# A change to a kernel

A Trainium2 kernel in Tile for eight cores. Each change is traced through the code before it is run; then its result is given, and at the end why.

## The inputs

From the reference program:

~~~python
kernel_name = 'mk_adaln_ffn_d2_seqx_r4_bd82c9'
~~~

The reference program's inputs, by name, type and shape, before any split over the cores:

~~~text
x: bfloat16 [64, 64, 1024]
cond_128: bfloat16 [64, 128]
fside_S_0: bfloat16 [64]
L0_cond_weight: bfloat16 [64, 16, 9]
L0_cond_c_weight: bfloat16 [64, 128]
L0_ffn_W_base: bfloat16 [1024, 1024]
L0_ffn_b_base: bfloat16 [1024]
L0_ffn_W_router: bfloat16 [8, 1024]
L0_ffn_lora_A: bfloat16 [8, 16, 1024]
L0_ffn_lora_B: bfloat16 [8, 1024, 16]
L1_cond_W0: bfloat16 [128, 128]
L1_cond_b0: bfloat16 [128]
L1_cond_W1: bfloat16 [128, 128]
L1_cond_b1: bfloat16 [128]
L1_cond_W2: bfloat16 [128, 8]
L1_cond_b2: bfloat16 [8]
L1_cond_weight: bfloat16 [8, 64, 64, 1]
L1_cond_bias_k: bfloat16 [8, 64]
L1_ffn_W_base: bfloat16 [1024, 1024]
L1_ffn_b_base: bfloat16 [1024]
L1_ffn_W_gate: bfloat16 [8, 1024]
L1_ffn_W_thr: bfloat16 [1024]
L1_ffn_b_thr: bfloat16 [1]
L1_ffn_A_w: bfloat16 [8, 16, 1024]
L1_ffn_B_w: bfloat16 [8, 1024, 16]
~~~

## The kernel

This version passes the check below. Lines that stand in the diff are not repeated here, as marked.

~~~python
from concourse import mybir
import concourse.bass as bass
from contextlib import ExitStack
from concourse.libnrt import PhysicalAddress, get_dma_mask_from_physical, logical_to_physical_core_id
BF = mybir.dt.bfloat16
F32 = mybir.dt.float32
ALU = mybir.AluOpType
ACTF = mybir.ActivationFunctionType
AX = mybir.AxisListType
ALL = ("core_a", "core_b", "hbm")
P = 128
NS = 8
C = 64
# ... lines 14 to 19 stand in the diff
BIG = 3.0e38
CHUNKS = [(q, h * 512, 512) for q in range(2) for h in range(2)] + [(2, 0, 512), (2, 512, 256), (2, 768, 256)]
CHUNKS += [(3, h * 256, 256) for h in range(4)]
def input_shard_spec():
# ... lines 24 to 32 stand in the diff
        "L1_ffn_W_thr": (ALL,),
        "L1_ffn_A_w": (None, None, ALL),
        "L1_ffn_B_w": (None, ALL, None),
    }
def kernel(tc, ins, outs):
    nc = tc.nc
    out = outs[0]
    groups = [list(range(8))]
    x = ins["x"]
# ... lines 42 to 62 stand in the diff
        pad(0)
        zero = cp.tile([P, 256], BF, name="zero")
        nc.vector.memset(zero[:], 0.0)
        junk = cp.tile([P, 1], F32, name="junk")
        nc.scalar.activation(junk[:], zero[:, 0:1], ACTF.Gelu)
        def warm(n):
# ... lines 69 to 93 stand in the diff
            nc.gpsimd.affine_select(
                out=kmask[:], in_=kmask[:], compare_op=ALU.is_ge, fill=0.0, base=0,
                pattern=[[-8, 8]], channel_multiplier=1,
            )
            nc.gpsimd.affine_select(
# ... lines 99 to 116 stand in the diff
        wc0 = cp.tile([P, P], BF, name="wc0")
        wc1 = cp.tile([P, P], BF, name="wc1")
        wc2 = cp.tile([P, 8], BF, name="wc2")
        bc0 = cp.tile([P, 1], BF, name="bc0")
        bc1 = cp.tile([P, 1], BF, name="bc1")
        b2b = cp.tile([P, 8], BF, name="b2b")
        wk = cp.tile([P, 4, C], BF, name="wk")
# ... lines 124 to 324 stand in the diff
            nc.scalar.copy(attT[:], tat[:])
        def aggb_2():
            pab = pm.tile([P, NS * C], F32, name="mm")
            nc.tensor.matmul(pab[:], lhsT=attT[:], rhs=bkd[:].rearrange("p n o -> p (n o)"), start=True, stop=True)
            nc.scalar.copy(aggb[:], pab[:])
        prod = cp.tile([P, 4, C, 8], F32, name="prod")
        aggw = cp.tile([P, 4, C], F32, name="aggw")
        aggd = cp.tile([P, 4, 2, C], BF, name="aggd")
        def agg_prod(eng, q):
            eng.tensor_tensor(
                prod[:, q], wkT[:].rearrange("p k o -> p o k"),
                attP[:, q].unsqueeze(1).to_broadcast([P, C, 8]), op=ALU.mult,
            )
        def agg_sum(q):
            nc.vector.reduce_sum(aggw[:, q], prod[:, q], axis=AX.X)
            nc.vector.tensor_copy(aggd[0:C, q, 0, :], aggw[0:C, q])
            nc.vector.tensor_copy(aggd[C:P, q, 1, :], aggw[C:P, q])
# ... lines 342 to 361 stand in the diff
                nc.vector.tensor_scalar(nmx[:], m8[:, 0:1], -1.0, None, op0=ALU.mult)
                nc.scalar.activation(ex[:], lt, ACTF.Exp, bias=nmx[:])
                nc.vector.memset(m8[:, 2:8], BIG)
                mr = sp.tile([P, 8], F32, name="mr")
                nc.vector.match_replace(mr[:], m8[:], lt, BIG)
                nc.vector.scalar_tensor_tensor(
                    w[:], mr[:], BIG, ex[:], op0=ALU.is_ge, op1=ALU.mult, accum_out=ws[:]
                )
            else:
                es = sp.tile([P, 1], F32, name="es")
                ez = sp.tile([P, 1], F32, name="ez")
                nc.scalar.activation(ez[:], hp[:, P + 8:P + 9], ACTF.Exp, bias=nbth[:], scale=-1.0)
                nc.vector.reduce_max(nmx[:], lt, axis=AX.X, negate=True)
                nc.scalar.activation(ex[:], lt, ACTF.Exp, bias=nmx[:], accum_out=es[:])
                nc.vector.tensor_scalar(ez[:], ez[:], 1.0, 8.0, op0=ALU.add, op1=ALU.mult)
                nc.vector.reciprocal(ez[:], ez[:])
                between()
                nc.vector.tensor_tensor(es[:], es[:], ez[:], op=ALU.mult)
                nc.vector.scalar_tensor_tensor(
                    w[:], ex[:], es[:], zf8[:], op0=ALU.subtract, op1=ALU.max, accum_out=ws[:]
                )
                nc.vector.scalar_tensor_tensor(ws[:], ws[:], 0.0, ws[:], op0=ALU.is_equal, op1=ALU.add)
            rs = sp.tile([P, 1], F32, name="rs")
# ... lines 385 to 391 stand in the diff
        class Ffn:
            def __init__(self, layer, yt, pieces, evict):
                self.layer, self.yt, self.pieces, self.evict = layer, yt, pieces, evict
                self.accs = {}
            def down(self):
                self.hp = lora_a(self.layer, self.yt)
            def gate(self, *between):
                self.hw = gates(self.layer, self.hp, *between)
            def base(self, i, lo=0, hi=KB):
# ... lines 401 to 410 stand in the diff
                self.hT = sp.tile([P, P], BF, name="hT")
                nc.scalar.mul(self.hT[:], ht[:], 2.0)
# ... lines 413 to 420 stand in the diff
        x1 = [cp.tile([P, L], BF, name=f"x1_{q}") for q in range(4)]
# ... lines 422 to 432 stand in the diff
        def mix(q, lo=0, hi=KB, n=4):
            for k0 in range(lo, hi, n):
                pcv = pm.tile([P, 4, P], F32, name="mm")
                for b in range(n):
                    nc.tensor.matmul(
                        pcv[:, b, :], lhsT=x1[q][:, (k0 + b) * P:(k0 + b + 1) * P],
                        rhs=aggd[:, q].rearrange("p d o -> p (d o)"), start=True, stop=True,
                    )
                nc.vector.tensor_tensor(
                    y0[q][:, k0:k0 + n, :], pcv[:, 0:n, :],
                    aggb[:, q * P:(q + 1) * P].unsqueeze(1).to_broadcast([P, n, P]), op=ALU.add,
                )
        def layer1(q):
            def evict(acc, c0, n):
                for i, (cq, d0, m) in enumerate(CHUNKS):
                    if cq == q and c0 <= d0 < c0 + n:
# ... lines 449 to 462 stand in the diff
                mix(mixed)
# ... lines 464 to 470 stand in the diff
            f.finish(0)
            if nxt:
                nxt.down()
# ... lines 474 to 550 stand in the diff
            return logical_to_physical_core_id(chip + rank, arm.node_id_4, trn_type="TRN2")
        for arm in tc.SwitchCoreId([mybir.EngineType.Pool, mybir.EngineType.SP], n=256):
            me = arm.logical % 8
            root = phys(0, arm)
            if me == 0:
                cc.wait_entry_barrier(synchronizes=[land[0][:]])
                total = sum(get_dma_mask_from_physical(phys(r, arm), root).bit_count() for r in range(1, 8))
                for i, (q, c0, n) in enumerate(CHUNKS):
                    cc.wait_inc(cc.sems[i], total, acquire=[land[i][:]])
                    nc.sync.dma_start(out=outv[q, :, :, c0:c0 + n], in_=land[i][:])
            else:
                to = PhysicalAddress.from_phys(root, node_id=arm.node_id_4)
                mask = get_dma_mask_from_physical(phys(me, arm), root)
                for i in range(nch):
                    cc.remote_dma(
                        land[i][:, me, :], land[i][:, 0, :], remote_sem=cc.sems[i],
                        pid=to.pnc, routing_id=to.rid, dma_engine_mask=mask,
                    )
~~~

## The check

Each version is built for the chip and then run in the instruction-level simulator with its race detector on. The run must end, and the outputs must be finite and agree with the reference within bounds. A version can fail by a data race, a semaphore race, a deadlock, NaN or inf, wrong values, a read of memory that it has not written, or a refusal by the build. The simulator fills memory that was never written with NaN and refuses most reads of bytes that still belong to an earlier tile. Tile gives a tile its slot at its first write; tiles of one tag take their slots in the order in which the code first writes them, while other ready work may be reordered; a deadlock over slots is found when the kernel is built. The race detector takes semaphore waits and drains, with what follows from them, as order. Queue order serves between TensorE's matmuls and transposes, except in the row-tile case below; on another engine it does not order a compute instruction's write after an earlier compute instruction's read, whatever the distance. It also counts as data races, when nothing orders them, two engines on one PSUM bank and 32-partition quadrant, reads included; two matmuls from different row tiles of one tiling mode into one bank and quadrant; and two Pool instructions in which different Q7 cores both read or both write the same 16 partitions, the cores being counted from each operand's start partition. A wait on an engine's compute instruction covers its earlier compute instructions. Most reads of SBUF or PSUM bytes last written under another tensor's name are refused, padding included.

## Change 1, to the kernel above

~~~diff
--- before.py
+++ after.py
@@ -14,6 +14,9 @@
 L = 1024
 KB = 8
 XW = 1032
+NA = 17
+ND0 = KB * NA + L + P
+CUT0 = [0, KB * NA + 2 * P, KB * NA + 5 * P, ND0]
 PA = 652
 PB = 640
 GO = 140
@@ -24,9 +27,9 @@
     return {
         "x": (ALL, None, None),
         "cond_128": (ALL, None),
-        "L0_ffn_W_base": (None, ALL),
-        "L0_ffn_W_router": (None, ALL),
-        "L0_ffn_lora_A": (None, None, ALL),
+        "L0_ffn_W_base": (ALL, None),
+        "L0_ffn_W_router": (ALL, None),
+        "L0_ffn_lora_A": (ALL, None, None),
         "L0_ffn_lora_B": (None, ALL, None),
         "L1_ffn_W_base": (None, ALL),
         "L1_ffn_W_gate": (None, ALL),
@@ -42,21 +45,22 @@
     with (
         tc.sbuf_pool(name="const", bufs=1) as cp,
         tc.sbuf_pool(name="small", bufs=4) as sp,
-        tc.psum_pool(name="pm", bufs=5) as pm,
-        tc.psum_pool(name="ph", bufs=2) as ph,
+        tc.psum_pool(name="pm", bufs=6) as pm,
+        tc.psum_pool(name="ph", bufs=1) as ph,
         tc.psum_pool(name="pt", bufs=1) as pt,
         ExitStack() as stack,
     ):
-        wta = [cp.tile([P, KB, PA], BF, name=f"wta{i}") for i in range(2)]
-        wtb = [cp.tile([P, KB, PB], BF, name=f"wtb{i}") for i in range(2)]
+        w0 = [cp.tile([P, 8, b - a], BF, name=f"w0_{a}") for a, b in zip(CUT0, CUT0[1:])]
+        wta = cp.tile([P, KB, PA], BF, name="wta")
+        wtb = cp.tile([P, KB, PB], BF, name="wtb")
         land = [cp.tile([P, 8, n], BF, name=f"land{i}") for i, (_, _, n) in enumerate(CHUNKS)]
         nch = len(CHUNKS)
         cc = stack.enter_context(tc.collective(
-            replica_groups=groups, shared_outs=[*(t[:] for t in wta + wtb + land)], sems=nch + 4,
+            replica_groups=groups, shared_outs=[*(t[:] for t in w0 + [wta, wtb] + land)], sems=nch + 5,
         ))
         order = stack.enter_context(tc.manual_schedule())
         xx = [cp.tile([P, 2, XW], BF, name=f"xx{q}") for q in range(4)]
-        xs = [(xx[n // 2], n % 2) for n in range(NS)]
+        xr = cp.tile([P, 4, L], BF, name="xr")
         def pad(q):
             nc.vector.memset(xx[q][:, :, 0:4], 0.0)
             nc.vector.memset(xx[q][:, :, 1026:XW], 0.0)
@@ -69,25 +73,16 @@
             pw = ph.tile([P, 512], F32, name="h")
             for _ in range(n):
                 nc.tensor.matmul(pw[:, 0:256], lhsT=zero[:, 0:P], rhs=zero[:], start=True, stop=True)
-        warm(13)
-        for q in range(1, 4):
-            pad(q)
-        gmask = cp.tile([C, 4], BF, name="gmask")
-        nc.gpsimd.memset(gmask[:], 1.0)
-        nc.gpsimd.affine_select(
-            out=gmask[:], in_=gmask[:], compare_op=ALU.is_ge, fill=0.0, base=0,
-            pattern=[[-16, 4]], channel_multiplier=1,
-        )
-        nc.gpsimd.affine_select(
-            out=gmask[:], in_=gmask[:], compare_op=ALU.is_ge, fill=0.0, base=15,
-            pattern=[[16, 4]], channel_multiplier=-1,
-        )
+        warm(10)
+        pad(1)
         ident = cp.tile([P, P], BF, name="ident")
         nc.gpsimd.memset(ident[:], 1.0)
         nc.gpsimd.affine_select(
             out=ident[:], in_=ident[:], compare_op=ALU.is_equal, fill=0.0, base=0,
             pattern=[[-1, P]], channel_multiplier=1,
         )
+        ones = cp.tile([1, P], BF, name="ones")
+        nc.vector.memset(ones[:], 1.0)
         kmask = cp.tile([P, 8], BF, name="kmask")
         def build_kmask():
             nc.gpsimd.memset(kmask[:], 1.0)
@@ -99,18 +94,19 @@
                 out=kmask[:], in_=kmask[:], compare_op=ALU.is_ge, fill=0.0, base=7,
                 pattern=[[8, 8]], channel_multiplier=-1,
             )
-        def load_x(eng, q, up, s=slice(0, 2)):
-            lo, o = (C, 3) if up else (0, 4)
+        def load_x(eng, q, z):
             eng.dma_start(
-                out=xx[q][lo:lo + C, s, o:o + L], in_=x[2 * q + s.start:2 * q + s.stop].rearrange("n c l -> c n l")
-            )
-        def shift_x(copy, q):
-            copy(xx[q][C:P, :, 3:3 + L], xx[q][0:C, :, 4:4 + L])
+                out=xx[q][z:P:2, :, 4 - z:4 - z + L], in_=x[2 * q:2 * q + 2].rearrange("n c l -> c n l")
+            )
+        def load_r(q):
+            nc.sync.dma_start(out=xr[:, q, :], in_=x[2 * q:2 * q + 2].rearrange("n c l -> (n c) l"))
         cwn = cp.tile([C, 16, 9], BF, name="cwn")
-        wn = [cp.tile([P, 8, P], BF, name=f"wn{i}") for i in range(2)]
-        an = [cp.tile([P, P], BF, name=f"an{i}") for i in range(2)]
+        wn0 = cp.tile([P, L], BF, name="wn0")
+        an0 = cp.tile([NA, L], BF, name="an0")
+        wn1 = cp.tile([P, 8, P], BF, name="wn1")
+        an1 = cp.tile([P, P], BF, name="an1")
+        rn1 = cp.tile([9, P], BF, name="rn1")
         bn = [cp.tile([P, 8, 16], BF, name=f"bn{i}") for i in range(2)]
-        rn = [cp.tile([8 + i, P], BF, name=f"rn{i}") for i in range(2)]
         condn = cp.tile([NS, P], BF, name="condn")
         ccwn = cp.tile([C, P], BF, name="ccwn")
         fsb = cp.tile([P, C], BF, name="fsb")
@@ -124,201 +120,213 @@
         bk = cp.tile([P, C], BF, name="bk")
         nc.vector.memset(bk[:], 0.0)
         bth = cp.tile([P, 1], BF, name="bth")
+        brow = cp.tile([1, 2, L], BF, name="brow")
         bb = [cp.tile([P, L], BF, name=f"bb{i}") for i in range(2)]
-        nc.sync.dma_start(out=cwn[:], in_=ins["L0_cond_weight"][:, :, :])
-        load_x(nc.scalar, 0, True, slice(0, 1))
-        load_x(nc.sync, 0, False, slice(0, 1))
-        load_x(nc.scalar, 0, True, slice(1, 2))
-        load_x(nc.sync, 0, False, slice(1, 2))
-        nc.scalar.dma_start(out=wn[0][:], in_=ins["L0_ffn_W_base"].rearrange("(p b) d -> p b d", b=8))
-        load_x(nc.sync, 1, False)
-        load_x(nc.scalar, 1, True)
-        nc.sync.dma_start(out=an[0][:], in_=ins["L0_ffn_lora_A"].rearrange("e r d -> (e r) d"))
-        nc.scalar.dma_start(out=rn[0][:], in_=ins["L0_ffn_W_router"][:, :])
-        load_x(nc.sync, 2, False)
-        load_x(nc.sync, 3, False)
+        nc.sync.dma_start(out=wn0[:], in_=ins["L0_ffn_W_base"][:, :])
+        nc.scalar.dma_start(out=an0[0:16, :], in_=ins["L0_ffn_lora_A"].rearrange("e r d -> (e r) d"))
+        nc.sync.dma_start(out=an0[16:17, :], in_=ins["L0_ffn_W_router"][:, :])
+        nc.scalar.dma_start(out=cwn[:], in_=ins["L0_cond_weight"][:, :, :])
+        load_x(nc.sync, 0, 0)
+        load_x(nc.scalar, 0, 1)
+        load_x(nc.sync, 1, 0)
+        load_x(nc.sync, 1, 1)
         nc.sync.dma_start(out=bn[0][:], in_=ins["L0_ffn_lora_B"].rearrange("e o r -> o e r"))
-        wrep = cp.tile([C, 10, 4, 16], BF, name="wrep")
-        nc.vector.memset(wrep[:, 9], 0.0)
-        def fill_wrep(eng, k0, k1):
-            n = k1 - k0
-            eng.tensor_tensor(
-                wrep[:, k0:k1], cwn[:, :, k0:k1].rearrange("c i k -> c k i").unsqueeze(2).to_broadcast([C, n, 4, 16]),
-                gmask[:].unsqueeze(1).unsqueeze(3).to_broadcast([C, n, 4, 16]), op=ALU.mult,
-            )
-        fill_wrep(nc.vector, 0, 6)
-        fill_wrep(nc.gpsimd, 6, 9)
         nc.gpsimd.dma_start(out=condn[:], in_=ins["cond_128"][:, :])
         nc.gpsimd.dma_start(out=ccwn[:], in_=ins["L0_cond_c_weight"][:, :])
         nc.gpsimd.dma_start(out=fsb[:], in_=ins["fside_S_0"][:].partition_broadcast(P))
         nc.gpsimd.dma_start(out=wc0[:], in_=ins["L1_cond_W0"][:, :])
         nc.gpsimd.dma_start(out=bc0[:], in_=ins["L1_cond_b0"][:].rearrange("(p a) -> p a", a=1))
-        nc.gpsimd.dma_start(out=wc1[:], in_=ins["L1_cond_W1"][:, :])
-        nc.gpsimd.dma_start(out=bc1[:], in_=ins["L1_cond_b1"][:].rearrange("(p a) -> p a", a=1))
-        nc.gpsimd.dma_start(out=wc2[:], in_=ins["L1_cond_W2"][:, :])
-        nc.sync.dma_start(out=b2b[:], in_=ins["L1_cond_b2"][:].partition_broadcast(P))
-        nc.sync.dma_start(
-            out=wk[:], in_=ins["L1_cond_weight"].rearrange("(a k) o i z -> (k o) a (i z)", k=2)
-        )
-        nc.sync.dma_start(out=bk[0:8, :], in_=ins["L1_cond_bias_k"][:, :])
-        nc.sync.dma_start(out=bth[:], in_=ins["L1_ffn_b_thr"][:].partition_broadcast(P))
-        pay = [cp.tile([P, PA + PB], BF, name=f"pay{i}") for i in range(2)]
-        for i in range(2):
-            nc.vector.memset(pay[i][:, P + 8 + i:GO], 0.0)
-        def shard_w(i):
+        def gather(j, dst, src):
+            sem = cc.sems[nch + j]
+            inc = cc.remote_dma_broadcast_einops(dst[:], src, remote_sem=sem, repeat="R p f -> S p R f")
+            cc.wait_inc(sem, inc, acquire=[dst[:]])
+        pay0 = cp.tile([P, ND0], BF, name="pay0")
+        pay1 = cp.tile([P, PA + PB], BF, name="pay1")
+        nc.vector.memset(pay1[:, P + 9:GO], 0.0)
+        def gather0(j):
+            gather(j, w0[j], pay0[:, CUT0[j]:CUT0[j + 1]])
+        def strided(t, kb):
+            o = kb // 4 * 512 + 3 - kb % 4
+            return t[:, o:o + 509:4]
+        def shard_w0(kbs, copy):
+            tw = pm.tile([P, 8, P], BF, name="mm")
+            n = len(kbs)
+            for j, kb in enumerate(kbs):
+                nc.tensor.transpose(tw[:, j, :], strided(wn0, kb), ident[:])
+            o = KB * NA + kbs[0] * P
+            copy(pay0[:, o:o + n * P], tw[:, 0:n, :].rearrange("p a b -> p (a b)"))
+        def shard_a0():
+            ta = pt.tile([P, KB, NA + 1], BF, name="t")
+            for kb in range(KB):
+                nc.tensor.transpose(ta[:, kb, 0:NA], strided(an0, kb), ident[0:NA, 0:NA])
+            nc.vector.tensor_copy(pay0[:, 0:KB * NA].rearrange("p (k a) -> p k a", a=NA), ta[:, :, 0:NA])
+        def shard_b(i, dst):
+            tb = pt.tile([P, P], BF, name="t")
+            nc.tensor.transpose(tb[:], bn[i][:].rearrange("o e r -> o (e r)"), ident[:])
+            nc.vector.tensor_copy(dst, tb[:])
+        def shard_w1():
             tw = pm.tile([P, 8, P], BF, name="mm")
             for b in range(8):
-                nc.tensor.transpose(tw[:, b, :], wn[i][:, b, :], ident[:])
-            return tw
-        def shard_w_out(i, tw):
+                nc.tensor.transpose(tw[:, b, :], wn1[:, b, :], ident[:])
             for h in range(2):
                 c = GO + 512 * h
-                dst = pay[i][:, c:c + 512].rearrange("d (p b) -> d b p", b=8)
+                dst = pay1[:, c:c + 512].rearrange("d (p b) -> d b p", b=8)
                 nc.scalar.copy(dst, tw[:, :, 64 * h:64 * h + 64])
-        def shard_a(i):
-            nr = 8 + i
+        def shard_a1():
             ta = pt.tile([P, P + 16], BF, name="t")
-            nc.tensor.transpose(ta[:, 0:P], an[i][:], ident[:])
-            nc.tensor.transpose(ta[:, P:P + nr], rn[i][:], ident[0:nr, 0:nr])
-            nc.vector.tensor_copy(pay[i][:, 0:P + nr], ta[:, 0:P + nr])
-        def shard_b(i):
-            tb = pt.tile([P, P], BF, name="t")
-            nc.tensor.transpose(tb[:], bn[i][:].rearrange("o e r -> o (e r)"), ident[:])
-            nc.vector.tensor_copy(pay[i][:, PA + 512:PA + PB], tb[:])
-        def gather(i, part):
-            dst = (wta, wtb)[part][i]
-            src = pay[i][:, 0:PA] if part == 0 else pay[i][:, PA:PA + PB]
-            sem = cc.sems[nch + 2 * i + part]
-            inc = cc.remote_dma_broadcast_einops(dst[:], src, remote_sem=sem, repeat="R p f -> S p R f")
-            cc.wait_inc(sem, inc, acquire=[dst[:]])
-        tcw = pt.tile([P, 5, C], BF, name="t")
-        for m in range(5):
-            nc.tensor.transpose(
-                tcw[:, m, :], wrep[:, 2 * m:2 * m + 2].rearrange("c k g i -> c (k g i)"), ident[0:C, 0:C]
-            )
-        cw = cp.tile([P, 5, C], BF, name="cw")
-        nc.vector.tensor_copy(cw[:], tcw[:])
-        y0 = [cp.tile([P, KB, P], BF, name=f"y0_{q}") for q in range(4)]
+            nc.tensor.transpose(ta[:, 0:P], an1[:], ident[:])
+            nc.tensor.transpose(ta[:, P:P + 9], rn1[:], ident[0:9, 0:9])
+            nc.vector.tensor_copy(pay1[:, 0:P + 9], ta[:, 0:P + 9])
+        cwd = cp.tile([C, 10, 16, 2], BF, name="cwd")
+        nc.vector.memset(cwd[:], 0.0)
+        cw = cp.tile([P, 14, 16], BF, name="cw")
+        nc.vector.memset(cw[:], 0.0)
+        shard_w0([0, 1], nc.vector.tensor_copy)
+        shard_a0()
+        shard_w0([2, 3, 4], nc.scalar.copy)
+        shard_w0([5, 6, 7], nc.scalar.copy)
+        gather0(0)
+        for z in range(2):
+            nc.vector.tensor_copy(cwd[:, 1 - z:10 - z, :, z], cwn[:].rearrange("c i k -> c k i"))
+        gather0(1)
+        warm(2)
+        tcw = ph.tile([P, 10, 16], F32, name="h")
+        for a in range(10):
+            for g in range(4):
+                nc.tensor.matmul(
+                    tcw[32 * g:32 * g + 32, a, :], lhsT=cwd[:, a].rearrange("c i z -> c (i z)"),
+                    rhs=ident[0:C, 16 * g:16 * g + 16], start=True, stop=True,
+                )
+        nc.vector.tensor_copy(cw[:, 2:12, :], tcw[:])
         sbc = cp.tile([P, NS * C], F32, name="sbc")
-        def conv(q, hb):
-            pcv = pm.tile([P, 4, P], F32, name="mm")
-            for s, b in ((s, b) for s in range(2) for b in range(4)):
-                kb = hb * 4 + b
-                t, j = xs[2 * q + s]
-                if True:
-                    for m in range(5):
-                        o = kb * P + 2 * m
-                        nc.tensor.matmul(
-                            pcv[:, b, s * C:(s + 1) * C], lhsT=t[:, j, o:o + P], rhs=cw[:, m, :],
-                            start=(m == 0), stop=(m == 4),
-                        )
-            return pcv
-        def conv_out(q, hb, pcv):
-            nc.vector.tensor_tensor(
-                y0[q][:, hb * 4:hb * 4 + 4, :], pcv[:],
-                sbc[:, q * P:(q + 1) * P].unsqueeze(1).to_broadcast([P, 4, P]), op=ALU.add,
-            )
-        warm(2)
-        c00 = conv(0, 0)
-        shard_w_out(0, shard_w(0))
-        c01 = conv(0, 1)
-        tct = ph.tile([P, 80], BF, name="h")
+        tct = pt.tile([P, 80], BF, name="t")
         nc.tensor.transpose(tct[:, 0:8], condn[:], ident[0:8, 0:8])
         nc.tensor.transpose(tct[:, 8:72], ccwn[:], ident[0:C, 0:C])
         ct = cp.tile([P, 72], BF, name="ct")
         nc.vector.tensor_copy(ct[:], tct[:, 0:72])
         condT, ccwT = ct[:, 0:8], ct[:, 8:72]
-        shift_x(nc.vector.tensor_copy, 2)
-        c10 = conv(1, 0)
-        shard_a(0)
-        gather(0, 0)
         ps = ph.tile([P, NS, C], F32, name="h")
         for n in range(NS):
             nc.tensor.matmul(ps[:, n, :], lhsT=ct[:, n:n + 1].to_broadcast([P, P]), rhs=ccwT, start=True, stop=True)
         nc.vector.tensor_tensor(
             sbc[:].rearrange("p (n c) -> p n c", c=C), ps[:], fsb[:].unsqueeze(1).to_broadcast([P, NS, C]), op=ALU.add
         )
-        conv_out(0, 0, c00)
-        conv_out(0, 1, c01)
-        conv_out(1, 0, c10)
-        nc.gpsimd.dma_start(out=bb[0][:], in_=ins["L0_ffn_b_base"][:].partition_broadcast(P))
-        nc.gpsimd.dma_start(out=wn[1][:], in_=ins["L1_ffn_W_base"].rearrange("(p b) d -> p b d", b=8))
-        nc.gpsimd.dma_start(out=an[1][:], in_=ins["L1_ffn_A_w"].rearrange("e r d -> (e r) d"))
-        nc.gpsimd.dma_start(out=rn[1][0:8, :], in_=ins["L1_ffn_W_gate"][:, :])
-        nc.gpsimd.dma_start(out=rn[1][8:9, :], in_=ins["L1_ffn_W_thr"][:].rearrange("(a c) -> a c", a=1))
+        y0 = [cp.tile([P, KB, P], BF, name=f"y0_{q}") for q in range(4)]
+        def conv(q):
+            pcv = [pm.tile([P, 2, 2, C], F32, name="mm") for _ in range(4)]
+            for s in range(2):
+                for h in range(2):
+                    for m in range(6):
+                        o = 512 * h + 2 * m
+                        for g in range(4):
+                            r = slice(32 * g, 32 * g + 32)
+                            nc.tensor.matmul(
+                                pcv[g][:, s, h, :], lhsT=xx[q][r, s, o:o + 509:4],
+                                rhs=cw[r, 2 * m:2 * m + 4, :].rearrange("p f c -> p (f c)"),
+                                start=(m == 0), stop=(m == 5),
+                            )
+            bias = sbc[:, q * P:(q + 1) * P].rearrange("p (s g c) -> p s g c", s=2, g=4)
+            dst = y0[q][:].rearrange("p k (s g c) -> p s k g c", s=2, g=4)
+            for g in range(4):
+                nc.vector.tensor_tensor(
+                    dst[:, :, :, g, :], pcv[g][:].rearrange("p s h (f c) -> p s (h f) c", c=16),
+                    bias[:, :, g, :].unsqueeze(2).to_broadcast([P, 2, KB, 16]), op=ALU.add,
+                )
+        conv(0)
+        conv(1)
+        shard_b(0, pay0[:, ND0 - P:ND0])
+        nc.gpsimd.dma_start(out=wc1[:], in_=ins["L1_cond_W1"][:, :])
+        nc.gpsimd.dma_start(out=bc1[:], in_=ins["L1_cond_b1"][:].rearrange("(p a) -> p a", a=1))
+        gather0(2)
+        pad(2)
+        pad(3)
+        load_r(0)
+        load_r(1)
+        load_x(nc.sync, 2, 0)
+        load_x(nc.sync, 2, 1)
+        nc.sync.dma_start(out=wn1[:], in_=ins["L1_ffn_W_base"].rearrange("(p b) d -> p b d", b=8))
+        nc.sync.dma_start(out=an1[:], in_=ins["L1_ffn_A_w"].rearrange("e r d -> (e r) d"))
+        nc.sync.dma_start(out=rn1[0:8, :], in_=ins["L1_ffn_W_gate"][:, :])
+        nc.sync.dma_start(out=rn1[8:9, :], in_=ins["L1_ffn_W_thr"][:].rearrange("(a c) -> a c", a=1))
+        nc.sync.dma_start(out=bn[1][:], in_=ins["L1_ffn_B_w"].rearrange("e o r -> o e r"))
+        load_r(2)
+        load_x(nc.sync, 3, 0)
+        load_x(nc.sync, 3, 1)
+        load_r(3)
+        for i in range(2):
+            nc.gpsimd.dma_start(out=brow[:, i, :], in_=ins[f"L{i}_ffn_b_base"][:].rearrange("(a l) -> a l", a=1))
+        nc.gpsimd.dma_start(out=wc2[:], in_=ins["L1_cond_W2"][:, :])
+        nc.gpsimd.dma_start(out=b2b[:], in_=ins["L1_cond_b2"][:].partition_broadcast(P))
+        nc.gpsimd.dma_start(
+            out=wk[:], in_=ins["L1_cond_weight"].rearrange("(a k) o i z -> (k o) a (i z)", k=2)
+        )
+        nc.gpsimd.dma_start(out=bk[0:8, :], in_=ins["L1_cond_bias_k"][:, :])
+        nc.gpsimd.dma_start(out=bth[:], in_=ins["L1_ffn_b_thr"][:].partition_broadcast(P))
         build_kmask()
-        c11 = conv(1, 1)
-        shard_b(0)
-        gather(0, 1)
-        nc.gpsimd.dma_start(out=bn[1][:], in_=ins["L1_ffn_B_w"].rearrange("e o r -> o e r"))
-        nc.gpsimd.dma_start(out=bb[1][:], in_=ins["L1_ffn_b_base"][:].partition_broadcast(P))
-        conv_out(1, 1, c11)
-        p1 = ph.tile([P, 8], F32, name="h")
-        nc.tensor.matmul(p1[:], lhsT=wc0[:], rhs=condT, start=True, stop=True)
+        def spread_bias(i):
+            for h in range(0, L, 512):
+                pb = pm.tile([P, 512], F32, name="mm")
+                nc.tensor.matmul(pb[:], lhsT=ones[:], rhs=brow[:, i, h:h + 512], start=True, stop=True)
+                nc.scalar.copy(bb[i][:, h:h + 512], pb[:])
+        def residual(eng, q):
+            eng.tensor_tensor(xr[:, q, :], xr[:, q, :], bb[0][:], op=ALU.add)
         h1 = cp.tile([P, 8], BF, name="h1")
-        nc.scalar.activation(h1[:], p1[:], ACTF.Gelu, bias=bc0[:])
-        shift_x(nc.scalar.copy, 3)
-        c20 = conv(2, 0)
-        conv_out(2, 0, c20)
-        p2 = ph.tile([P, 8], F32, name="h")
-        nc.tensor.matmul(p2[:], lhsT=wc1[:], rhs=h1[:], start=True, stop=True)
         h2 = cp.tile([P, 8], BF, name="h2")
-        nc.scalar.activation(h2[:], p2[:], ACTF.Gelu, bias=bc1[:])
-        c21 = conv(2, 1)
-        conv_out(2, 1, c21)
         wkd = cp.tile([P, 4, 2, C], BF, name="wkd")
         wkT = cp.tile([P, 8, C], BF, name="wkT")
-        nc.vector.tensor_copy(wkd[:], wk[:].unsqueeze(2).to_broadcast([P, 4, 2, C]))
-        p3 = ph.tile([P, 8, 8], F32, name="h")
-        for n in range(NS):
-            nc.tensor.matmul(p3[:, n, :], lhsT=h2[:, n:n + 1].to_broadcast([P, P]), rhs=wc2[:], start=True, stop=True)
         lg = cp.tile([P, 8, 8], F32, name="lg")
-        nc.vector.tensor_tensor(lg[:], p3[:], b2b[:].unsqueeze(1).to_broadcast([P, 8, 8]), op=ALU.add)
         lmx = cp.tile([P, 8], F32, name="lmx")
-        nc.vector.reduce_max(lmx[:], lg[:], axis=AX.X)
-        nc.vector.tensor_tensor(lg[:], lg[:], lmx[:].unsqueeze(2).to_broadcast([P, 8, 8]), op=ALU.subtract)
-        nc.scalar.activation(lg[:], lg[:], ACTF.Exp)
-        c30 = conv(3, 0)
-        conv_out(3, 0, c30)
         lsm = cp.tile([P, 8], F32, name="lsm")
-        nc.vector.reduce_sum(lsm[:], lg[:], axis=AX.X)
-        nc.vector.reciprocal(lsm[:], lsm[:])
         att = cp.tile([P, 8, 8], F32, name="att")
-        nc.vector.tensor_tensor(att[:], lg[:], lsm[:].unsqueeze(2).to_broadcast([P, 8, 8]), op=ALU.mult)
         attb = cp.tile([P, P], BF, name="attb")
-        nc.vector.memset(attb[:, C:P], 0.0)
-        nc.vector.tensor_copy(attb[:, 0:C], att[:].rearrange("p n k -> p (n k)"))
         attP = cp.tile([P, 4, 8], F32, name="attP")
-        av = att[:].rearrange("p (q s) k -> p q s k", s=2)
-        nc.vector.tensor_copy(attP[0:C], av[0:C, :, 0, :])
-        nc.vector.tensor_copy(attP[C:P], av[C:P, :, 1, :])
         nbth = cp.tile([P, 1], F32, name="nbth")
-        nc.vector.tensor_scalar(nbth[:], bth[:], -1.0, None, op0=ALU.mult)
-        twk = pt.tile([P, 4, 2, C], BF, name="t")
-        for a in range(4):
-            nc.tensor.transpose(
-                twk[:, a].rearrange("p k o -> p (k o)"), wkd[:, a].rearrange("p d i -> p (d i)"), ident[:]
-            )
-        nc.scalar.copy(wkT[:], twk[:].rearrange("p a k o -> p (a k) o"))
         krep = cp.tile([P, 16, 8], BF, name="krep")
-        nc.gpsimd.tensor_copy(krep[:], ident[:, 0:8].unsqueeze(1).to_broadcast([P, 16, 8]))
-        pbk = ph.tile([P, C], F32, name="h")
-        nc.tensor.matmul(
-            pbk[:], lhsT=krep[:].rearrange("p n k -> p (n k)"), rhs=bk[:], start=True, stop=True
-        )
         bkn = cp.tile([P, C], BF, name="bkn")
-        nc.scalar.copy(bkn[:], pbk[:])
-        c31 = conv(3, 1)
-        conv_out(3, 1, c31)
-        xb = cp.tile([P, 4, L], BF, name="xb")
-        def residual(eng, q):
-            for s, o in ((0, 4), (1, 3)):
-                t, j = xs[2 * q + s]
-                r = slice(s * C, (s + 1) * C)
-                eng.tensor_tensor(xb[r, q, :], t[r, j, o:o + L], bb[0][r, :], op=ALU.add)
+        bkd = cp.tile([P, NS, C], BF, name="bkd")
+        def hidden(w, b, src, dst):
+            pz = ph.tile([P, 8], F32, name="h")
+            nc.tensor.matmul(pz[:], lhsT=w[:], rhs=src, start=True, stop=True)
+            nc.scalar.activation(dst[:], pz[:], ACTF.Gelu, bias=b[:])
+        def att_logits():
+            p3 = ph.tile([P, 8, 8], F32, name="h")
+            for n in range(NS):
+                nc.tensor.matmul(
+                    p3[:, n, :], lhsT=h2[:, n:n + 1].to_broadcast([P, P]), rhs=wc2[:], start=True, stop=True
+                )
+            nc.vector.tensor_tensor(lg[:], p3[:], b2b[:].unsqueeze(1).to_broadcast([P, 8, 8]), op=ALU.add)
+            nc.vector.reduce_max(lmx[:], lg[:], axis=AX.X)
+            nc.vector.tensor_tensor(lg[:], lg[:], lmx[:].unsqueeze(2).to_broadcast([P, 8, 8]), op=ALU.subtract)
+            nc.scalar.activation(lg[:], lg[:], ACTF.Exp)
+            nc.vector.tensor_copy(wkd[:], wk[:].unsqueeze(2).to_broadcast([P, 4, 2, C]))
+            nc.vector.reduce_sum(lsm[:], lg[:], axis=AX.X)
+            nc.vector.reciprocal(lsm[:], lsm[:])
+            nc.vector.tensor_tensor(att[:], lg[:], lsm[:].unsqueeze(2).to_broadcast([P, 8, 8]), op=ALU.mult)
+            nc.vector.memset(attb[:, C:P], 0.0)
+            nc.vector.tensor_copy(attb[:, 0:C], att[:].rearrange("p n k -> p (n k)"))
+            av = att[:].rearrange("p (q s) k -> p q s k", s=2)
+            nc.vector.tensor_copy(attP[0:C], av[0:C, :, 0, :])
+            nc.vector.tensor_copy(attP[C:P], av[C:P, :, 1, :])
+            nc.vector.tensor_scalar(nbth[:], bth[:], -1.0, None, op0=ALU.mult)
+            nc.gpsimd.tensor_copy(krep[:], ident[:, 0:8].unsqueeze(1).to_broadcast([P, 16, 8]))
+        def att_weights():
+            twk = pt.tile([P, 4, 2, C], BF, name="t")
+            for a in range(4):
+                nc.tensor.transpose(
+                    twk[:, a].rearrange("p k o -> p (k o)"), wkd[:, a].rearrange("p d i -> p (d i)"), ident[:]
+                )
+            nc.scalar.copy(wkT[:], twk[:].rearrange("p a k o -> p (a k) o"))
+            pbk = ph.tile([P, C], F32, name="h")
+            nc.tensor.matmul(
+                pbk[:], lhsT=krep[:].rearrange("p n k -> p (n k)"), rhs=bk[:], start=True, stop=True
+            )
+            nc.scalar.copy(bkn[:], pbk[:])
+            nc.gpsimd.tensor_tensor(
+                bkd[:], bkn[:].unsqueeze(1).to_broadcast([P, NS, C]),
+                kmask[:].unsqueeze(2).to_broadcast([P, NS, C]), op=ALU.mult,
+            )
         aggb = cp.tile([P, NS * C], F32, name="aggb")
         attT = cp.tile([P, P], BF, name="attT")
-        bkd = cp.tile([P, NS, C], BF, name="bkd")
         def aggb_1():
             tat = pt.tile([P, P], BF, name="t")
             nc.tensor.transpose(tat[:], attb[:], ident[:])
@@ -342,20 +350,24 @@
         zf8 = cp.tile([P, 8], F32, name="zf8")
         nc.vector.memset(zf8[:], 0.0)
         def lora_a(layer, yt):
-            nr = 8 + layer
             hp = ph.tile([P, P + 16], F32, name="h")
             for kb in range(KB):
-                nc.tensor.matmul(
-                    hp[:, 0:P + nr], lhsT=yt[:, kb, :], rhs=wta[layer][:, kb, 0:P + nr],
-                    start=(kb == 0), stop=(kb == KB - 1),
-                )
+                if layer == 0:
+                    o, w = hp[:, 0:P + 8].rearrange("p (e a) -> p e a", a=NA), w0[0][:, :, kb * NA:(kb + 1) * NA]
+                else:
+                    o, w = hp[:, 0:P + 9], wta[:, kb, 0:P + 9]
+                nc.tensor.matmul(o, lhsT=yt[:, kb, :], rhs=w, start=(kb == 0), stop=(kb == KB - 1))
             return hp
         def gates(layer, hp, between=lambda: None):
             ex = sp.tile([P, 8], F32, name="ex")
             w = sp.tile([P, 8], F32, name="w")
             ws = sp.tile([P, 1], F32, name="ws")
             nmx = sp.tile([P, 1], F32, name="nmx")
-            lt = hp[:, P:P + 8]
+            if layer == 0:
+                hv = hp[:, 0:P + 8].rearrange("p (e a) -> p e a", a=NA)
+                lt, hv = hv[:, :, 16], hv[:, :, 0:16]
+            else:
+                lt, hv = hp[:, P:P + 8], hp[:, 0:P].rearrange("p (e r) -> p e r", r=16)
             if layer == 0:
                 m8 = sp.tile([P, 8], F32, name="m8")
                 nc.vector.max(m8[:], lt)
@@ -385,7 +397,7 @@
             nc.vector.reciprocal(rs[:], ws[:])
             hw = sp.tile([P, 8, 16], BF, name="hw")
             nc.vector.scalar_tensor_tensor(
-                hw[:], hp[:, 0:P].rearrange("p (e r) -> p e r", r=16), rs[:],
+                hw[:], hv, rs[:],
                 w[:].unsqueeze(2).to_broadcast([P, 8, 16]), op0=ALU.mult, op1=ALU.mult,
             )
             return hw
@@ -401,10 +413,17 @@
                 c0, n = self.pieces[i]
                 if lo == 0:
                     self.accs[i] = pm.tile([P, 512], F32, name="mm")
-                wa, wb = wta[self.layer], wtb[self.layer]
+                acc = self.accs[i][:, 0:n]
+                if self.layer == 0:
+                    acc = acc.rearrange("p (r o) -> p r o", o=P)
                 for kb in range(lo, hi):
-                    w = wa[:, kb, GO + c0:GO + c0 + n] if c0 < 512 else wb[:, kb, c0 - 512:c0 - 512 + n]
-                    nc.tensor.matmul(self.accs[i][:, 0:n], lhsT=self.yt[:, kb, :], rhs=w, start=(kb == 0), stop=False)
+                    if self.layer == 0:
+                        j = 0 if kb < 2 else 1 if kb < 5 else 2
+                        o = KB * NA + kb * P - CUT0[j]
+                        w = w0[j][:, c0 // P:(c0 + n) // P, o:o + P]
+                    else:
+                        w = wta[:, kb, GO + c0:GO + c0 + n] if c0 < 512 else wtb[:, kb, c0 - 512:c0 - 512 + n]
+                    nc.tensor.matmul(acc, lhsT=self.yt[:, kb, :], rhs=w, start=(kb == 0), stop=False)
             def turn(self):
                 ht = pt.tile([P, P], BF, name="t")
                 nc.tensor.transpose(ht[:], self.hw[:].rearrange("p e r -> p (e r)"), ident[:])
@@ -413,8 +432,10 @@
             def finish(self, i, evicts=None):
                 c0, n = self.pieces[i]
                 acc = self.accs[i][:, 0:n]
-                b = wtb[self.layer][:, c0 // P:(c0 + n) // P, 512:PB]
-                nc.tensor.matmul(acc, lhsT=self.hT[:], rhs=b, start=False, stop=True)
+                b = w0[2][:, c0 // P:(c0 + n) // P, 3 * P:4 * P] if self.layer == 0 else wtb[:, c0 // P:(c0 + n) // P, 512:PB]
+                nc.tensor.matmul(
+                    acc.rearrange("p (r o) -> p r o", o=P), lhsT=self.hT[:], rhs=b, start=False, stop=True
+                )
                 for d, m in evicts or [(0, n)]:
                     self.evict(acc[:, d:d + m], c0 + d, m)
                 return acc, c0
@@ -422,11 +443,7 @@
         x1b = [cp.tile([P, L], BF, name=f"x1b_{q}") for q in range(4)]
         def layer0(q):
             def evict(acc, c0, n):
-                step = 256 if q == 3 and c0 else n
-                for d in range(0, n, step):
-                    nc.vector.tensor_tensor(
-                        x1[q][:, c0 + d:c0 + d + step], acc[:, d:d + step], xb[:, q, c0 + d:c0 + d + step], op=ALU.add
-                    )
+                nc.vector.tensor_tensor(x1[q][:, c0:c0 + n], acc, xr[:, q, c0:c0 + n], op=ALU.add)
             return Ffn(0, y0[q], [(0, 512), (512, 512)], evict)
         def add_b1(eng, q, lo=0, hi=L):
             eng.tensor_tensor(x1b[q][:, lo:hi], x1[q][:, lo:hi], bb[1][:, lo:hi], op=ALU.add)
@@ -449,14 +466,11 @@
                         nc.vector.tensor_tensor(
                             land[i][:, 0, :], acc[:, d0 - c0:d0 - c0 + m], x1b[q][:, d0:d0 + m], op=ALU.add
                         )
-            return Ffn(1, y0[q], [(0, 512), (512, 512)] if q < 3 else [(0, 512), (512, 256), (768, 256)], evict)
+            pieces = [(0, 512), (512, 512)], [(0, 512), (512, 256), (768, 256)], [(c, 256) for c in range(0, L, 256)]
+            return Ffn(1, y0[q], pieces[max(0, q - 1)], evict)
         f0 = [layer0(q) for q in range(4)]
         f1 = [layer1(q) for q in range(4)]
         nc.vector.memset(aggd[:], 0.0)
-        nc.gpsimd.tensor_tensor(
-            bkd[:], bkn[:].unsqueeze(1).to_broadcast([P, NS, C]),
-            kmask[:].unsqueeze(2).to_broadcast([P, NS, C]), op=ALU.mult,
-        )
         def first(f, mixed=None, extra=()):
             f.base(0, 0, 6)
             if mixed is not None:
@@ -464,7 +478,7 @@
             for e in extra:
                 e()
             f.base(0, 6, 8)
-        def second(f, nxt=None, halfmix=None):
+        def second(f, nxt=None):
             f.base(1, 0, 2)
             f.turn()
             f.base(1, 2, 4)
@@ -474,77 +488,91 @@
                 nxt.gate()
             f.base(1, 4, 8)
             f.finish(1)
-        nc.vector.memset(aggd[:], 0.0)
-        agg_prod(nc.gpsimd, 0)
-        nc.gpsimd.tensor_tensor(
-            bkd[:], bkn[:].unsqueeze(1).to_broadcast([P, NS, C]),
-            kmask[:].unsqueeze(2).to_broadcast([P, NS, C]), op=ALU.mult,
-        )
-        f0[0].down()
-        f0[0].gate()
+        hidden(wc0, bc0, condT, h1)
+        warm(8)
+        fa, fb = f0[0], f0[1]
+        fa.down()
+        fa.base(0, 0, 2)
+        fa.base(1, 0, 2)
+        fa.gate()
+        fb.down()
+        fb.base(0, 0, 2)
+        fb.base(1, 0, 2)
+        fb.gate()
+        fa.base(0, 2, 5)
+        fa.turn()
+        fa.base(1, 2, 5)
+        hidden(wc1, bc1, h1[:], h2)
+        fb.base(0, 2, 5)
+        fb.turn()
+        fb.base(1, 2, 5)
+        spread_bias(0)
+        residual(nc.vector, 0)
+        fa.base(0, 5, 8)
+        fa.finish(0)
+        fa.base(1, 5, 8)
+        fa.finish(1)
+        residual(nc.vector, 1)
+        fb.base(0, 5, 8)
+        fb.finish(0)
+        fb.base(1, 5, 8)
+        fb.finish(1)
+        att_logits()
+        conv(2)
+        shard_w1()
+        shard_a1()
+        gather(3, wta, pay1[:, 0:PA])
+        f0[2].down()
+        f0[2].gate()
+        f0[2].base(0, 0, 4)
+        shard_b(1, pay1[:, PA + 512:PA + PB])
+        gather(4, wtb, pay1[:, PA:PA + PB])
+        att_weights()
+        residual(nc.gpsimd, 2)
+        for q in range(4):
+            agg_prod(nc.gpsimd, q)
+        add_b1(nc.gpsimd, 0)
+        add_b1(nc.gpsimd, 1)
+        f0[2].base(0, 4, 8)
+        spread_bias(1)
+        aggb_1()
+        f0[2].turn()
+        conv(3)
         agg_sum(0)
-        aggb_1()
-        f0[0].base(0)
-        tw1 = shard_w(1)
-        f0[0].turn()
-        shard_w_out(1, tw1)
-        f0[1].down()
-        residual(nc.vector, 0)
-        f0[0].finish(0)
-        shard_a(1)
-        gather(1, 0)
-        f0[1].gate()
-        f0[0].base(1, 0, 4)
-        shard_b(1)
-        gather(1, 1)
-        f0[0].base(1, 4, 8)
+        f0[2].base(1, 0, 4)
         aggb_2()
-        f0[0].finish(1)
-        for q in (1, 2, 3):
-            agg_prod(nc.gpsimd, q)
-        residual(nc.gpsimd, 2)
-        add_b1(nc.gpsimd, 0)
-        first(f0[1], 0, [lambda: residual(nc.vector, 1)])
-        second(f0[1], f1[0])
-        add_b1(nc.gpsimd, 1)
-        first(f1[0], None, [lambda: agg_sum(1), lambda: agg_sum(2)])
-        second(f1[0], f0[2])
-        first(f0[2], 1)
-        second(f0[2], f1[1])
+        f0[2].finish(0)
+        f0[2].base(1, 4, 8)
+        mix(0)
+        f0[2].finish(1)
+        f1[0].down()
+        f1[0].gate()
+        first(f1[0], None, [lambda: agg_sum(1), lambda: residual(nc.vector, 3)])
+        second(f1[0], f0[3])
+        first(f0[3], 1, [lambda: agg_sum(2)])
+        second(f0[3], f1[1])
         first(f1[1], 2, [lambda: add_b1(nc.vector, 2)])
+        agg_sum(3)
         second(f1[1], f1[2])
-        first(f1[2], None, [lambda: agg_sum(3), lambda: residual(nc.vector, 3)])
-        f0[3].down()
+        first(f1[2], 3, [lambda: add_b1(nc.vector, 3)])
         f1[2].turn()
-        f0[3].gate()
-        f0[3].base(0, 0, 2)
+        f1[2].base(1, 0, 4)
         f1[2].finish(0)
-        f0[3].base(0, 2, 8)
-        f0[3].turn()
-        f0[3].base(1, 0, 2)
-        f0[3].finish(0)
-        f0[3].base(1, 2, 6)
-        add_b1(nc.vector, 3, 0, 512)
-        mix(3, 0, 4)
-        f0[3].base(1, 6, 8)
-        f0[3].finish(1)
-        f1[2].base(1, 0, 3)
-        mix(3, 4, 6, 2)
-        f1[2].base(1, 3, 4)
-        mix(3, 6, 8, 2)
+        f1[3].down()
+        f1[3].gate()
         f1[2].base(1, 4, 8)
-        acc, c0 = f1[2].finish(1, [(0, 256)])
-        f1[3].down()
-        f1[3].gate(lambda: f1[2].evict(acc[:, 256:512], c0 + 256, 256))
-        add_b1(nc.vector, 3, 512, 1024)
+        f1[2].finish(1)
+        f1[2].base(2)
+        f1[2].finish(2)
         f1[3].base(0)
         f1[3].turn()
         f1[3].base(1, 0, 4)
         f1[3].finish(0)
         f1[3].base(1, 4, 8)
         f1[3].finish(1)
-        f1[3].base(2)
-        f1[3].finish(2)
+        for i in (2, 3):
+            f1[3].base(i)
+            f1[3].finish(i)
         outv = out.rearrange("(R q s) c l -> q (s c) R l", q=4, s=2)
         def phys(rank, arm):
             chip = arm.logical - arm.logical % 8
~~~

### Trace

1. The diff, hunk by hunk.
 - Constants: NA=17, ND0=136+1024+128=1288, CUT0=[0,392,776,1288].
 - Inputs: the L0 base, router and lora_A are sharded on axis 0.
 - Pools: pm 6, ph 1, pt 1. `w0` (three tiles) replaces the first `wta/wtb` pair. Semaphores nch+5. `xr` is added.
 - Setup: warm(10), pad(1), `ones`; gmask is removed.
 - Loads: load_x writes partitions `z:P:2`; load_r is new; wn0, an0, wn1, an1, rn1 and `brow` are new.
 - The startup block: wrep is removed; pay0, pay1, gather, shard functions, cwd, cw, row-tiled conv, `spread_bias`, `residual`, hidden, att_logits and att_weights are added. Both DMAs into `bb[0]` and `bb[1]` are removed.
 - lora_a, gates, base and finish gain layer-0 layouts; layer0 evict reads xr; layer1 pieces change.
 - The main sequence is rewritten.

2. PSUM space: pm 6 + ph 1 + pt 1 = 8 banks, which the Trainium skill's PSUM page gives as the whole. Is any tile over 2 KiB? `tw` is 8*128*2 = 2048 bytes, `ps` 8*64*4 = 2048, `tcw` 640, `pcv[g]` 1024. All fit one bank.

3. The 17-wide transpose: `ta[:, kb, 0:NA]` writes an odd count of bf16. The skill's PSUM page says such a transpose writes pairs and zeroes the half-word after an odd end. Row kb starts at byte 36*kb, a multiple of 4; the extra half-word is column 17, inside `NA + 1` = 18, and is not read. It closes.

4. Convolution indices. `cwd[:, 1 - z:10 - z, :, z]` puts tap k at a=k+1 for z=0 and a=k for z=1. The tcw matmul yields partition 32g+2i+z, which matches load_x's partition 2c+z for c=16g+i. Column col holds x[col-4+z]. With o=512h+2m and step 4, output p, f reads x[512h+4p+2m-4+z] with tap 2m+f-3+z, so l=512h+4p+3-f. First trip m=0: cw rows 0:4, of which 0 and 1 are the zero memset. Last m=5: rows 10:14, inside 14. `strided` takes 512*(kb//4)+3-kb%4 by 4, the same order. The largest column is 512+10+508=1030 < 1032, and pad(q) precedes each load: 0 and 1 early, 2 and 3 before their load_x. The values agree.

5. Row tiles in conv: could two row tiles meet in one bank? `pcv = [pm.tile(...) for _ in range(4)]` with `pcv[g]` gives each row group a separate bank. Within a bank, groups (s,h) are finished before the next start, since m runs inside h; start clears bits, not data. In tcw the column tiles 32g write different quadrants from the same rows 0:64. No conflict.

6. Slots of "mm". conv(0) holds 4 and conv_out frees them; conv(1) likewise. Then fa.base(0), fa.base(1), fb.base(0), fb.base(1) hold 4, and spread_bias(0) takes 2 more: 6. Its copies free these, and the finishes free the rest. Middle: f0[2].base(0,0,4) holds 1, conv(3) adds 4: 5. base(1) then aggb_2 add at most 2 beside evicted conv tiles. Last: f1[3] holds 2, evicts, then one at a time. "h" with one slot: fa.down is read by fa.gate before fb.down writes; hidden(wc1) follows fb.gate. No cycle of slots appears.

7. Gathers. sems indices 11..15 with nch=11 and nch+5=16. gather0(0) sends columns 0:392, written by shard_a0 (0:136) and shard_w0([0,1]) (136:392). gather0(1) sends 392:776, blocks 2..4. gather0(2) sends 776:1288, blocks 5..7 plus B, with shard_b(0) written before it. gather(3) sends pay1 0:652: P+9 columns, the memset to 140, and the weights up to 652; gather(4) sends the remaining 640. Every byte is written first.

8. `bb`, whose DMA loads were removed. Who writes it now? The only writer printed is `nc.scalar.copy(bb[i][:, h:h + 512], pb[:])` inside `spread_bias(i)`. It is called twice: `spread_bias(0)` before `residual(nc.vector, 0)`, and `spread_bias(1)` later. For bb[0], the readers are residual(vector,0), residual(vector,1), residual(gpsimd,2) and residual(vector,3), all after its spread. That half closes.

9. For bb[1], the readers are add_b1: `eng.tensor_tensor(x1b[q][:, lo:hi], x1[q][:, lo:hi], bb[1][:, lo:hi], op=ALU.add)`. The sequence in the new code is:
 `att_weights()`, `residual(nc.gpsimd, 2)`, four agg_prod, `add_b1(nc.gpsimd, 0)`, `add_b1(nc.gpsimd, 1)`, `f0[2].base(0, 4, 8)`, `spread_bias(1)`.
 Two adds over columns 0:1024 are thus traced before any write of bb[1]. Does something earlier fill it? The old `nc.gpsimd.dma_start(out=bb[1][:], ...)` is deleted; the brow DMAs fill `brow`, a different tile; no memset names bb. Could the dependency tracker turn it round? Dependencies follow code order, so the later scalar copy becomes a write after a read and waits for the adds, never the reverse. The order within each engine is also held by `tc.manual_schedule()`.

10. The consequence: the first add on Pool takes 1024 columns of bb[1] that nobody wrote. The tile has not even had its first write, the point at which a slot is given. That is a read of unwritten memory on all eight cores. If it ran on, NaN would pass to x1b[0], then through layer1's evict into land[0] and the output. add_b1(vector,2) and add_b1(vector,3) follow spread_bias(1) and are sound.

11. The remaining readers, briefly. agg_prod reads wkT (att_weights) and attP (att_logits), both earlier. agg_sum(0) comes before mix(0), agg_sum(1) before mix(1), agg_sum(2) before mix(2), agg_sum(3) before mix(3). aggb_2 comes before mix(0), and bkd is made in att_weights. mix(q) overwrites y0[q] after f0[q]'s last base. Pieces: q=2 gives (0,512),(512,256),(768,256) and q=3 four of 256, matching CHUNKS.

12. Weighing: layouts, banks, slots and semaphores close. The one fault is certain on every schedule: add_b1 for q=0 and q=1 reads bb[1] ahead of its only writer. The forecast is a stop on a read of never-written memory; NaN would be its later sign, since the read itself comes first.

Verdict before the run: it reads memory that it has not written, or goes out of bounds (chance of passing: 4 in 100).

### Result

The version read memory that it had not written, or went out of bounds.

~~~text
concourse.bass_interp.WorkerFailure: Worker process crashed during simulation: 1 (exit code 1), 2 (exit code 1), 3 (exit code 1), 4 (exit code 1), 5 (exit code 1), 6 (exit code 1), 7 (exit code 1), 8 (exit code 1)
Worker 1 raised RuntimeError: Attempt to read data for sbuf tensor bb1_183 (id: 54) accessed memory that's uninitialized
(The other workers' errors are in this exception's `raised`, and on stderr.)
~~~

## Trying a fix

Steps 9 and 10 found this fault. The uninitialized `bb1_183` is `bb[1]`, read by `add_b1(nc.gpsimd, 0)` ahead of `spread_bias(1)`. The repair must put that writer before both Pool adds; moving the adds behind it changes no engine's own order. The `bb[0]` readers need nothing.

~~~diff
--- before.py
+++ after.py
@@ -532,8 +532,8 @@
         for q in range(4):
             agg_prod(nc.gpsimd, q)
+        f0[2].base(0, 4, 8)
+        spread_bias(1)
         add_b1(nc.gpsimd, 0)
         add_b1(nc.gpsimd, 1)
-        f0[2].base(0, 4, 8)
-        spread_bias(1)
         aggb_1()
         f0[2].turn()
~~~

Both adds now follow the two scalar copies that fill all 1024 columns of `bb[1]`, so they wait for them. Only TensorE and ScalarE work is passed over, so the Pool queue and the six "mm" slots keep their order, and x1b[0] is still written before layer 1 evicts. The remaining risk is a second fault in the late rewritten sequence or the final sends, hidden until now; the index and slot counts speak against it. Chance of passing: 85 in 100.

The patched version passed the check.

The run confirms the patched order in the simulator; the patched version was not run on a chip. The patch cures the fault, since both adds now wait for the copies that they need. It keeps the rest of the change and gives up only the chance for these adds to overlap `f0[2].base(0, 4, 8)`; they need the result of the bias spread in any correct order. Calling `spread_bias(1)` ahead of the adds in their old place would also mend it; no run tested that.

## Why change 1 failed

Tile draws dependencies in code order: a copy traced after a read becomes a write after a read and waits for it. The check refuses most reads of never-written memory, this one included. Before the change, `nc.gpsimd.dma_start(out=bb[1][:], ...)` stood ahead of every `add_b1` and protected these lines.

A chip would be harmed, by the code's own order: the adds would take whatever bytes SBUF held in place of `L1_ffn_b_base`, and these pass through `x1b` into `land` and the output (not run).

The trace in hindsight. The forecast was right, and by the true cause; steps 9 and 10 decided it, and they hold on the order of the reads and the writer. Step 6 is false in one name: it says that `conv_out` frees the banks of `conv(0)`, but the change deletes `conv_out`; the `nc.vector.tensor_tensor` calls at the end of the new `conv` free them, and its count of slots stands. Step 9's remark on `tc.manual_schedule()` is a guess, since its meaning is not printed, but the dependency argument does not need it. The result settles the unwritten read; that all 8 workers crashed fits step 10, though only worker 1's text is printed. The pass of the patched version settles for the simulator the doubts on banks, slots and gathers in steps 2 to 7.

To carry over. When a change replaces an early load of a tile by a helper that computes it, list every reader of that tile, per index, and check that each stands after the helper call for that same index.
